# Dropping the intermediate store of the attention residual: layer-norm statistics travel with the routed rows, and the expert phase rebuilds the residual and scatters the finished sum

A Trainium2 kernel in raw Bass, reviewed for correctness before it was run.

## The reference

~~~python
import numpy as np
import jax
import jax.numpy as jnp
def _softmax(x, axis=-1):
    return jax.nn.softmax(x, axis=axis)
def _gelu(x):
    return jax.nn.gelu(x, approximate=True)
def _silu(x):
    return jax.nn.silu(x)
def _sigmoid(x):
    return jax.nn.sigmoid(x)
def _layernorm(x, axis=-1, eps=1e-05):
    m = jnp.mean(x, axis=axis, keepdims=True)
    v = jnp.var(x, axis=axis, keepdims=True)
    return (x - m) / jnp.sqrt(v + eps)
def _scatter_add(tgt, idx, src, axis=0):
    return tgt.at[idx].add(src)
def _segment_sum(src, seg, n):
    return jax.ops.segment_sum(src, seg, n)
kernel_name = 'mk_flamingo_gated_d1_seqx_r4_4ac406'
def setup_inputs(seed: int=0):
    np.random.seed(seed)
    _w = jnp.asarray
    def _rec_inputs():
        import jax
        import jax.numpy as jnp
        _rk = jax.random.key(seed)
        x = -0.0002928 + 1 * jax.random.normal(jax.random.fold_in(_rk, 1), (128, 128, 256), jnp.float32)
        _lenS = 128 - jax.random.randint(jax.random.fold_in(_rk, 7), (128,), 0, max(1, 128 // 4) + 1, jnp.int32)
        _lenS2 = 128 - jax.random.randint(jax.random.fold_in(_rk, 8), (128,), 0, max(1, 128 // 4) + 1, jnp.int32)
        _ctx_1024P = jax.random.normal(jax.random.fold_in(_rk, 11), (128, 16, 256), jnp.float32)
        _ctx_1024c = jax.random.dirichlet(jax.random.fold_in(_rk, 511), 0.3 * jnp.ones((16,), jnp.float32), (128, 128))
        _ctx_1024t = jnp.einsum('bsk,bkd->bsd', _ctx_1024c, _ctx_1024P)
        _ctx_1024t = _ctx_1024t * jax.lax.rsqrt(jnp.mean(jnp.square(_ctx_1024t)) + 1e-12) * 0.953939
        ctx_1024 = -1.39393e-06 + 0.999914 * (_ctx_1024t + 0.3 * jax.random.normal(jax.random.fold_in(_rk, 611), (128, 128, 256), jnp.float32))
        fside_Bx16xSxS2_0 = 9.80324e-05 + 1.00009 * jax.random.normal(jax.random.fold_in(_rk, 12), (128, 16, 128, 128), jnp.float32)
        _g = jax.random.normal(jax.random.fold_in(_rk, 9001), (2, 1), jnp.float32)
        _g = jnp.sign(_g) * jnp.maximum(jnp.abs(_g), 1.0) + (_g == 0) * 1.0
        g_xattn = _g[0]
        g_ffn = _g[1]
        return (x, ctx_1024, fside_Bx16xSxS2_0, g_xattn, g_ffn)
    x, ctx_1024, fside_Bx16xSxS2_0, g_xattn, g_ffn = _rec_inputs()
    def _L0_xattn_setup():
        import jax, jax.numpy as jnp
        import numpy as np
        HIDDEN = 256
        HEADS = 16
        D = HIDDEN // HEADS
        RANK = 8
        ALPHA = 16.0
        SCALING = ALPHA / RANK
        SCALE = D ** (-0.5)
        def _lora_proj(x, W, b, A, B):
            base = jnp.einsum('bsh,oh->bso', x, W) + b
            low = jnp.einsum('bsh,rh->bsr', x, A)
            return base + SCALING * jnp.einsum('bsr,or->bso', low, B)
        key = jax.random.key(seed)
        ks = jax.random.split(key, 20)
        Bt, S = (2, 512)
        inp = {'q': jax.random.normal(ks[0], (Bt, S, HIDDEN), dtype=jnp.float32), 'k': jax.random.normal(ks[1], (Bt, S, HIDDEN), dtype=jnp.float32), 'v': jax.random.normal(ks[2], (Bt, S, HIDDEN), dtype=jnp.float32), 'attn_bias': jax.random.normal(ks[3], (Bt, HEADS, S, S), dtype=jnp.float32)}
        sd = HIDDEN ** (-0.5)
        for i, name in enumerate(['q', 'k', 'v']):
            base = 4 + 4 * i
            inp[f'W{name}'] = jax.random.normal(ks[base + 0], (HIDDEN, HIDDEN), dtype=jnp.float32) * sd
            inp[f'b{name}'] = jnp.zeros((HIDDEN,), dtype=jnp.float32)
            inp[f'A{name}'] = jax.random.normal(ks[base + 1], (RANK, HIDDEN), dtype=jnp.float32) * sd
            inp[f'B{name}'] = jnp.zeros((HIDDEN, RANK), dtype=jnp.float32)
        return inp
    _L0_xattn_all = _L0_xattn_setup()
    _L0_xattn_in = {k: v for k, v in _L0_xattn_all.items() if k in ('Wq', 'bq', 'Aq', 'Bq', 'Wk', 'bk', 'Ak', 'Bk', 'Wv', 'bv', 'Av', 'Bv')}
    del _L0_xattn_all
    def _L0_ffn_setup():
        import jax, jax.numpy as jnp
        import numpy as np
        H = 256
        I = 256
        E = 8
        key = jax.random.key(seed)
        ks = jax.random.split(key, 8)
        s = 0.02
        x = jax.random.normal(ks[0], (4, 512, H), dtype=jnp.float32)
        Wg = jax.random.normal(ks[1], (H, E), dtype=jnp.float32) * s
        bg = jnp.zeros((E,), dtype=jnp.float32)
        W1 = jax.random.normal(ks[2], (E, H, I), dtype=jnp.float32) * s
        b1 = jnp.zeros((E, I), dtype=jnp.float32)
        W2 = jax.random.normal(ks[3], (E, I, H), dtype=jnp.float32) * s
        b2 = jnp.zeros((E, H), dtype=jnp.float32)
        return {'x': x, 'Wg': Wg, 'bg': bg, 'W1': W1, 'b1': b1, 'W2': W2, 'b2': b2}
    _L0_ffn_all = _L0_ffn_setup()
    _L0_ffn_in = {k: v for k, v in _L0_ffn_all.items() if k in ('Wg', 'bg', 'W1', 'b1', 'W2', 'b2')}
    del _L0_ffn_all
    return {'x': x, 'ctx_1024': ctx_1024, 'fside_Bx16xSxS2_0': fside_Bx16xSxS2_0, 'g_xattn': g_xattn, 'g_ffn': g_ffn, 'L0_xattn_Wq': _L0_xattn_in['Wq'], 'L0_xattn_bq': _L0_xattn_in['bq'], 'L0_xattn_Aq': _L0_xattn_in['Aq'], 'L0_xattn_Bq': _L0_xattn_in['Bq'], 'L0_xattn_Wk': _L0_xattn_in['Wk'], 'L0_xattn_bk': _L0_xattn_in['bk'], 'L0_xattn_Ak': _L0_xattn_in['Ak'], 'L0_xattn_Bk': _L0_xattn_in['Bk'], 'L0_xattn_Wv': _L0_xattn_in['Wv'], 'L0_xattn_bv': _L0_xattn_in['bv'], 'L0_xattn_Av': _L0_xattn_in['Av'], 'L0_xattn_Bv': _L0_xattn_in['Bv'], 'L0_ffn_Wg': _L0_ffn_in['Wg'], 'L0_ffn_bg': _L0_ffn_in['bg'], 'L0_ffn_W1': _L0_ffn_in['W1'], 'L0_ffn_b1': _L0_ffn_in['b1'], 'L0_ffn_W2': _L0_ffn_in['W2'], 'L0_ffn_b2': _L0_ffn_in['b2']}
def reference(x, ctx_1024, fside_Bx16xSxS2_0, g_xattn, g_ffn, L0_xattn_Wq, L0_xattn_bq, L0_xattn_Aq, L0_xattn_Bq, L0_xattn_Wk, L0_xattn_bk, L0_xattn_Ak, L0_xattn_Bk, L0_xattn_Wv, L0_xattn_bv, L0_xattn_Av, L0_xattn_Bv, L0_ffn_Wg, L0_ffn_bg, L0_ffn_W1, L0_ffn_b1, L0_ffn_W2, L0_ffn_b2):
    import jax
    import jax.numpy as jnp
    def _L0_xattn_ref(q, k, v, attn_bias, Wq, bq, Aq, Bq, Wk, bk, Ak, Bk, Wv, bv, Av, Bv):
        import jax, jax.numpy as jnp
        import numpy as np
        HIDDEN = 256
        HEADS = 16
        D = HIDDEN // HEADS
        RANK = 8
        ALPHA = 16.0
        SCALING = ALPHA / RANK
        SCALE = D ** (-0.5)
        def _lora_proj(x, W, b, A, B):
            base = jnp.einsum('bsh,oh->bso', x, W) + b
            low = jnp.einsum('bsh,rh->bsr', x, A)
            return base + SCALING * jnp.einsum('bsr,or->bso', low, B)
        Bt, S, _ = q.shape
        qh = _lora_proj(q, Wq, bq, Aq, Bq).reshape(Bt, S, HEADS, D)
        kh = _lora_proj(k, Wk, bk, Ak, Bk).reshape(Bt, S, HEADS, D)
        vh = _lora_proj(v, Wv, bv, Av, Bv).reshape(Bt, S, HEADS, D)
        scores = jnp.einsum('bqhd,bkhd->bhqk', qh * SCALE, kh) + attn_bias
        p = jax.nn.softmax(scores, axis=-1)
        out = jnp.einsum('bhqk,bkhd->bqhd', p, vh)
        return out.reshape(Bt, S, HEADS * D)
    def _L0_ffn_ref(x, Wg, bg, W1, b1, W2, b2):
        import jax, jax.numpy as jnp
        import numpy as np
        H = 256
        I = 256
        E = 8
        B, S, Hd = x.shape
        xf = x.reshape(-1, Hd)
        logits = xf @ Wg + bg
        gates = jax.nn.softmax(logits, axis=-1)
        idx = jnp.argmax(gates, axis=-1)
        h = jax.nn.gelu(jnp.einsum('th,ehi->tei', xf, W1) + b1, approximate=False)
        y = jnp.einsum('tei,eih->teh', h, W2) + b2
        out = jnp.take_along_axis(y, idx[:, None, None], axis=1)[:, 0, :]
        return out.reshape(B, S, Hd)
    x = x + jnp.tanh(g_xattn[0]) * _L0_xattn_ref(_layernorm(x, axis=-1), ctx_1024, ctx_1024, fside_Bx16xSxS2_0, L0_xattn_Wq, L0_xattn_bq, L0_xattn_Aq, L0_xattn_Bq, L0_xattn_Wk, L0_xattn_bk, L0_xattn_Ak, L0_xattn_Bk, L0_xattn_Wv, L0_xattn_bv, L0_xattn_Av, L0_xattn_Bv)
    x = x + jnp.tanh(g_ffn[0]) * _L0_ffn_ref(_layernorm(x, axis=-1), L0_ffn_Wg, L0_ffn_bg, L0_ffn_W1, L0_ffn_b1, L0_ffn_W2, L0_ffn_b2)
    return x
_drawn_inputs = setup_inputs
def setup_inputs(seed=0):
    import zlib
    import numpy as np
    out = dict(_drawn_inputs(seed))
    spreads = {'L0_xattn_bq': (0.0, 0.1),
     'L0_xattn_Bq': (0.0, 0.1),
     'L0_xattn_bk': (0.0, 0.8),
     'L0_xattn_Bk': (0.0, 0.1),
     'L0_xattn_bv': (0.0, 0.1),
     'L0_xattn_Bv': (0.0, 0.1),
     'L0_ffn_bg': (0.0, 0.1),
     'L0_ffn_b1': (0.0, 0.539),
     'L0_ffn_b2': (0.0, 0.1)}
    factors = {}
    for name, (base, spread) in spreads.items():
        noise = np.random.default_rng([zlib.crc32(name.encode()), seed]).standard_normal(out[name].shape)
        drawn = base * np.exp(spread * noise) if base else spread * noise
        out[name] = jnp.asarray(drawn.astype(out[name].dtype))
    for name, factor in factors.items():
        out[name] = (out[name] * factor).astype(out[name].dtype)
    return out
~~~

## The kernel before

This version passed the check below.

Parts that the change does not touch are left out, as marked.

~~~python
from contextlib import ExitStack
import concourse.bass as bass
from concourse import mybir
F32 = mybir.dt.float32
I32 = mybir.dt.int32
BF16 = mybir.dt.bfloat16
ALU = mybir.AluOpType
ACT = mybir.ActivationFunctionType
AX = mybir.AxisListType
P = 128
N = 128
HID = 256
KC = HID // P
HEADS = 16
D = HID // HEADS
RANK = 8
LORA = 16.0 / RANK
EXPERTS = 8
EPS = 1e-5
TOKENS = N * P
U = 8
FT = 256
HALVES = FT // P
TILES = 72
FU = 8
NO_TOKEN = 1 << 20
STRIDE = TOKENS + FT
DUMMY = EXPERTS * STRIDE
ROW = 272
KINDS = 2 * EXPERTS
CELL = 32
STRIP = 32
STRIPS = P // STRIP
C_ID, C_TRI, C_ONE, C_IOTA, C_BASE = 0, 128, 256, 384, 416
C_HALF = 448
C_ODD, C_EVEN = 449, 450
C_END = 451
R_M = 0
R_J = R_M + EXPERTS * (TOKENS // FT)
R_J256 = R_J + TILES * KINDS
R_A = R_J256 + TILES
R_E = R_A + KINDS
R_END = R_E + EXPERTS
class At:
    def __init__(self, i, k, width):
        self.i, self.k, self.width = i, k, width
    def slot(self, m):
        return self.k % m
    def n(self, mul=1, add=0):
        v = self.k * mul + add
        return self.i * (self.width * mul) + v
    def per(self, m, mul=1, add=0):
        v = (self.k // m) * mul + add
        return self.i * (self.width // m * mul) + v
    def minus(self, lag):
        return At(self.i, self.k - lag, self.width)
    def reached(self, least):
        return not isinstance(self.i, int) or self.i * self.width + self.k >= least
def run_steps(eng, first, last, width, loop_rounds, body):
# ... lines 60 to 67 left out
def flamingo_block(nc, x, ctx_in, bias, g_xattn, g_ffn, wqT, bq, aq, bqT, wkT, bk, ak, bkT, wvT, bv, av, bvT,
                   wg, bg, w1, w2, b2, consts, row_consts, ids_const, out):
    ctx = ExitStack()
    with ctx:
        def sb(name, shape, dt=F32):
            return ctx.enter_context(nc.sbuf_tensor(name, shape, dt))
        def sem(name):
            return ctx.enter_context(nc.semaphore(name))
        rows_dram = nc.dram_tensor("rows_dram", (DUMMY + FT, ROW), F32, kind="Internal").ap()
        b2_dram = nc.dram_tensor("b2_dram", (EXPERTS, 3, HID), BF16, kind="Internal").ap()
# ... lines 78 to 86 left out
        W = {w: sb(f"w{w}", [P, KC, HID]) for w in "qkv"}
        A = {w: sb(f"a{w}", [RANK, HID]) for w in "qkv"}
        B = {w: sb(f"b{w}", [RANK, HID]) for w in "qkv"}
# ... lines 90 to 104 left out
        XT = sb("XT", [P, 2, 2 * KC, 2 * P])
        QT = sb("QT", [P, 2, KC, 2 * P])
        KT = sb("KT", [P, 2, KC, 2, 2, P])
        V = sb("V", [P, 8, HEADS, CELL])
        PT = sb("PT", [P, 2, HEADS * P])
        OT = sb("OT", [P, HEADS // 4 * P])
        negmax = sb("negmax", [P, 2, HEADS])
        rden = sb("rden", [P, HEADS])
        x2n = sb("x2n", [P, 8, ROW])
        xn2, x2id = x2n[:, :, 0:HID], x2n[:, :, HID]
        x2 = sb("x2", [P, 8, HID])
        x2T = sb("x2T", [P, 2, KC, P])
        st, mv = sb("st", [P, 2, 6]), sb("mv", [P, 2, 2])
        ve, rs, shift = sb("ve", [P, 2, 1]), sb("rs", [P, 2, 1]), sb("shift", [P, 2, 1])
        L = sb("L", [P, 4, EXPERTS])
        lmax, key, pick = sb("lmax", [P, 4]), sb("key", [P, 4, EXPERTS]), sb("pick", [P, 4])
        OH = sb("OH", [P, 4, EXPERTS])
        CNT = sb("CNT", [P, 5, EXPERTS])
        where = sb("where", [P, 4, EXPERTS])
        slot_f = sb("slot_f", [P, 4])
        slot_i = sb("slot_i", [P, 2, 4], I32)
        cnt = sb("cnt", [1, EXPERTS])
        over = sb("over", [1, EXPERTS, TOKENS // FT])
# ... lines 128 to 139 left out
        xg = sb("xg", [P, 8, HALVES, ROW])
        w2_sb = old_sc[:, 0:4 * KC * HID].rearrange("p (s w) -> p s w", s=4)
        xgT = sb("xgT", [P, 2, KC, FT])
        hT = sb("hT", [P, 2, KC, FT])
        w1_sb = sb("w1_sb", [P, 4, KC * HID + KC])
        b2_sb = sb("b2_sb", [P, 4, HID], BF16)
        b2_all, b2_rest = sb("b2_all", [EXPERTS, HID]), sb("b2_rest", [EXPERTS, HID])
        b2_parts = sb("b2_parts", [EXPERTS, 3, HID], BF16)
        og = sb("og", [P, 2, HALVES, HID])
        bank = [ctx.enter_context(nc.psum_tensor(f"bank{i}", [P, 512], F32)) for i in range(8)]
        b_s, b_t = bank[0:4], bank[4:6]
        b_x, b_o = bank[6], bank[7]
        b_v, b_x2 = b_s[2], b_s[3]
        o_ps = b_o[:].rearrange("p (h c) -> p h c", c=CELL)
        log_ps = o_ps[:, 0, D + 4:D + 4 + EXPERTS]
        pos_ps = o_ps[:, 1:HEADS:4, D + 4:D + 4 + EXPERTS]
        s_set = sem("s_set")
        s_bv, bv_in, s_b2, b2_out = sem("s_bv"), sem("bv_in"), sem("s_b2"), sem("b2_out")
        vacant_ok, vacant_out, tail_out = sem("vacant_ok"), sem("vacant_out"), sem("tail_out")
# ... lines 159 to 164 left out
        xt_ready, xt_evac = sem("xt_ready"), sem("xt_evac")
        v_ready, v_evac = sem("v_ready"), sem("v_evac")
        q_ready, q_evac, k_ready, k_evac = sem("q_ready"), sem("q_evac"), sem("k_ready"), sem("k_evac")
        s_ready, s_used, max_ok, sub_ok = sem("s_ready"), sem("s_used"), sem("max_ok"), sem("sub_ok")
        tr_ready, pt_ready = sem("tr_ready"), sem("pt_ready")
        o_ready, y_ok = sem("o_ready"), sem("y_ok")
        ot_ready, ot_evac = sem("ot_ready"), sem("ot_evac")
        rden_ok, x2_ok = sem("rden_ok"), sem("x2_ok")
        x2_out = [sem(f"x2_out{i}") for i in range(8)]
        x2_kept = [sem(f"x2_kept{i}") for i in range(8)]
        x2t_ready, x2t_evac = sem("x2t_ready"), sem("x2t_evac")
        l_ok, lmax_ok, lt_ok, key_ok, pick_ok, oh_ok, cnt0_ok, cnt_ok = (
            sem(t) for t in ("l_ok", "lmax_ok", "lt_ok", "key_ok", "pick_ok", "oh_ok", "cnt0_ok", "cnt_ok"))
        id_ok = sem("id_ok")
        pos_ok, where_ok, slotf_ok, slot_ok = (sem(t) for t in ("pos_ok", "where_ok", "slotf_ok", "slot_ok"))
        c_ready, s_tab, tab_ok = sem("c_ready"), sem("s_tab"), sem("tab_ok")
        w1_in = [sem(f"w1_in{i}") for i in range(4)]
        w2_in = [sem(f"w2_in{i}") for i in range(4)]
        ids_ok = sem("ids_ok")
        xg_in = [sem(f"xg_in{i}") for i in range(8)]
        gt_ready, gt_evac, h_ready, h_ok, y_ready, og_ok = (
            sem(t) for t in ("gt_ready", "gt_evac", "h_ready", "h_ok", "y_ready", "og_ok"))
        og_out = [sem(f"og_out{i}") for i in range(2)]
        SETUP_DMAS = 21
        SETUP_OPS = 15
        x_seq = x.rearrange("(a n) s h -> n s (a h)", a=1)
        ctx_seq = ctx_in.rearrange("(a n) s h -> n s (a h)", a=1)
        bias_seq = bias.rearrange("n h q k -> n q h k")
        out_rows = out.rearrange("n s h -> (n s) h")
        LOOP = (2, N // U - 1)
        FIRST, LAST = -6, N + 8
        FLOOP = (1, TILES // FU - 1)
        FFIRST, FLAST = -3, TILES + 1
        block = ctx.enter_context(nc.Block())
        def seq(i, k, lag):
            t = At(i, k - lag, U)
            if isinstance(i, int) and not 0 <= i * U + k - lag < N:
                return None
            return t
        def tile(i, k, lag):
            t = At(i, k - lag, FU)
            if isinstance(i, int) and not 0 <= i * FU + k - lag < TILES:
# ... lines 207 to 212 left out
        def _(sp):
# ... lines 214 to 222 left out
            load(bq_col[:], bq)
            load(bk_col[:], bk)
            load(bv_row[:], bv)
            load(b2_all[:], b2)
            load(bg_all[:], bg.partition_broadcast(P))
            load(wg_sb[:], wg)
            load(g_raw[:, 0:1], g_xattn.partition_broadcast(P))
            load(g_raw[:, 1:2], g_ffn.partition_broadcast(P))
            load(cnt[:], bg)
            sp.wait_ge(vacant_ok, 2)
            sp.dma_start(rows_dram[DUMMY:DUMMY + FT, :].rearrange("(p a) r -> p (a r)", p=P),
                         vacant[:]).then_inc(vacant_out, 16)
            sp.wait_ge(s_setg, 3)
            sp.wait_ge(s_bv, 4)
            sp.dma_start(bv_rows[0:3, :], bv_parts[:].rearrange("o p h -> o (p h)")).then_inc(bv_in, 16)
            sp.wait_ge(s_setg, 4)
            sp.wait_ge(s_b2, 4)
            sp.dma_start(b2_dram, b2_parts[:]).then_inc(b2_out, 16)
            def step(i, k):
                t = seq(i, k, -6)
                if t:
                    if t.reached(4):
                        sp.wait_ge(xt_ready, t.n(1, -3))
                        sp.nop(nofuse=True)
                    sp.dma_start(ctx_sb[:, t.slot(4), :], ctx_seq[t.n()]).then_inc(ctx_inn[t.slot(4)], 16)
                done = seq(i, k, 2)
                if done:
                    sp.wait_ge(x2_ok, done.n(1, 1))
                    sp.nop(nofuse=True)
                    sp.dma_start(out[done.n()], x2[:, done.slot(8), :]).then_inc(x2_kept[done.slot(8)], 16)
                if t:
                    if t.reached(8):
                        sp.wait_ge(x2_ok, t.n(1, -7))
                        sp.nop(nofuse=True)
                        sp.wait_ge(xn_ok, t.n(1, -7))
                        sp.nop(nofuse=True)
                    sp.dma_start(x_sb[:, t.slot(8), :], x_seq[t.n()]).then_inc(x_in[t.slot(8)], 16)
                t = seq(i, k, -3)
                if t:
                    if t.reached(4):
                        sp.wait_ge(tr_ready, t.n(4, -12))
                        sp.nop(nofuse=True)
                    for h in range(0, HEADS, 8):
                        sp.dma_start(sc[:, t.slot(4), h * P:(h + 8) * P].rearrange("p (h k) -> p h k", h=8),
                                     bias_seq[t.n(), :, h:h + 8, :]).then_inc(bias_in[t.slot(4)], 16)
            run_steps(sp, FIRST, LAST, U, LOOP, step)
            for q in x2_out + x2_kept:
                sp.wait_ge(q, 16 * (N // 8))
            sp.wait_ge(vacant_out, 16)
            sp.wait_ge(b2_out, 16)
            sp.wait_ge(tab_ok, 1)
            def fstep(i, k):
                t = tile(i, k, -3)
                if t:
                    if t.reached(8):
                        sp.wait_ge(og_ok, t.n(1, -7))
                        sp.nop(nofuse=True)
                    if not isinstance(i, int):
# ... lines 281 to 296 left out
                if isinstance(i, int) and 0 <= k < EXPERTS:
                    first = sp.value_load(tail_i[0:1, k:k + 1], min_val=0, max_val=DUMMY - FT)
                    sp.dma_start(rows_dram[bass.ds(first, FT), :].rearrange("(p a) r -> p (a r)", p=P),
                                 vacant[:]).then_inc(tail_out, 16)
            run_steps(sp, FFIRST, FLAST, FU, FLOOP, fstep)
            for q in og_out:
                sp.wait_ge(q, 16 * HALVES * TILES // 2)
        @block.gpsimd
        def _(pool):
            nc.gpsimd.memset(x2n[:], 0.0).then_inc(s_setg, 1)
            nc.gpsimd.memset(V[:], 1.0).then_inc(s_setg, 1)
            nc.gpsimd.memset(bv_rows[:], 0.0).then_inc(s_setg, 1)
            nc.gpsimd.memset(b2_sb[:], 0.0).then_inc(s_setg, 1)
            pool.wait_ge(s_setd, SETUP_OPS)
            def subtract_max(t, h):
                pool.wait_ge(max_ok, t.n(2, h + 1))
                s = sc[:, t.slot(4), 1024 * h:1024 * h + 1024].rearrange("p (h k) -> p h k", h=8)
                m = negmax[:, t.slot(2), 8 * h:8 * h + 8].unsqueeze(2).broadcast_to([P, 8, P])
                nc.gpsimd.tensor_tensor(s, s, m, ALU.add).then_inc(sub_ok, 1)
            def step(i, k):
                cur = seq(i, k, 0)
# ... lines 318 to 321 left out
                if norms:
                    a, b = norms
                    here = At(i, k, U)
                    pool.wait_ge(ve_ok, here.n(1, 6))
                    if seq(i, k, -4):
                        pool.wait_ge(xn_ok, here.n(1, 5))
                    if seq(i, k, 3):
                        pool.wait_ge(xn2_ok, here.n(1, -2))
                    nc.gpsimd.tensor_tensor(rs[:, a:b, 0], ve[:, a:b, 0], minus_half.broadcast_to([P, b - a]),
                                            ALU.pow).then_inc(rs_ok, 1)
                t = seq(i, k, 9)
                if t:
                    pool.wait_ge(slot_ok, t.per(4, 1, 1))
                    pool.wait_ge(id_ok, t.per(4, 1, 1))
                    pool.wait_ge(xn2_ok, t.n(1, 1))
                    pool.nop(nofuse=True)
                    g, j = t.k // 4 % 2, t.slot(4)
                    nc.gpsimd.indirect_dma_start(
                        rows_dram, bass.IndirectOffsetOnAxis(ap=slot_i[:, g, j:j + 1], axis=0),
                        x2n[:, t.slot(8), :], None).then_inc(x2_out[t.slot(8)], 16)
            run_steps(pool, FIRST, LAST, U, LOOP, step)
            for q in x2_kept:
                pool.wait_ge(q, 16 * (N // 8))
            def fstep(i, k):
                t = tile(i, k, 2)
                if t:
                    pool.wait_ge(ids_ok, t.n(1, 1))
                    pool.wait_ge(og_ok, t.n(1, 1))
                    pool.nop(nofuse=True)
                    for a in range(HALVES):
                        nc.gpsimd.indirect_dma_start(
                            out_rows, bass.IndirectOffsetOnAxis(ap=ids[:, t.slot(8), a:a + 1], axis=0),
                            og[:, t.slot(2), a, :], None, bounds_check=TOKENS - 1, oob_is_err=False,
                            compute_op=ALU.add
                        ).then_inc(og_out[t.slot(2)], 16)
            run_steps(pool, FFIRST, FLAST, FU, FLOOP, fstep)
        @block.tensor
        def _(pe):
            mm = nc.tensor.matmul
            pe.wait_ge(s_set, 16 * SETUP_DMAS)
            for n, w in enumerate("qkv"):
                for c in range(KC):
                    ins = mm(bank[n][:, c * HID:(c + 1) * HID], A[w][:, c * P:(c + 1) * P], B[w][:],
# ... lines 365 to 368 left out
            def scores(t):
                pair, sq = t.k // 2 % 2, t.slot(2)
                if sq == 0:
                    pe.wait_ge(q_evac, t.per(2, 1, 1))
                    pe.wait_ge(k_evac, t.per(2, 1, 1))
                if t.reached(1):
                    pe.wait_ge(s_used, t.n(4))
# ... lines 376 to 399 left out
            def step(i, k):
# ... lines 401 to 422 left out
                if qry and qry.slot(2) == 0:
                    if qry.reached(2):
                        pe.wait_ge(k_evac, qry.per(2))
                    project("q", qry, 0, q_ready)
                if ky and ky.slot(2) == 0:
                    pe.wait_ge(q_evac, ky.per(2, 1, 1))
                    project("k", ky, KC, k_ready)
                if prev:
# ... lines 431 to 433 left out
                if old:
                    pe.wait_ge(x2_ok, old.n(1, 1))
                elif was_gate:
                    pe.wait_ge(l_ok, was_gate.n(1, 1))
# ... lines 438 to 464 left out
                if old:
# ... lines 466 to 471 left out
                    for c in range(KC):
                        ins = nc.tensor.transpose(b_x2[:, c * P:c * P + P],
                                                  xn2[:, old.slot(8), c * P:c * P + P], ident)
                    ins.then_inc(x2t_ready, 1)
                if nxt:
                    pe.wait_ge(xn_ok, nxt.n(1, 1))
                    pe.wait_ge(ctx_inn[nxt.slot(4)], nxt.per(4, 16, 16))
                    if nxt.reached(1):
                        pe.wait_ge(xt_evac, nxt.n())
# ... lines 481 to 490 left out
            pe.wait_ge(pos_ok, N // 4)
            mm(b_o[:, 0:EXPERTS], ones, CNT[:, 4, :], start=True, stop=True).then_inc(c_ready, 1)
            def fstep(i, k):
                t = tile(i, k, -1)
                if t:
                    pe.wait_ge(xg_in[t.slot(8)], t.per(8, 16, 16))
                    if t.reached(2):
                        pe.wait_ge(gt_evac, t.n(1, -1))
# ... lines 499 to 505 left out
                if t:
                    pe.wait_ge(gt_evac, t.n(1, 1))
                    pe.wait_ge(w1_in[t.slot(4)], t.per(4, 16, 16))
                    if t.reached(2):
                        pe.wait_ge(h_ok, t.n(1, -1))
# ... lines 511 to 517 left out
                if t:
                    pe.wait_ge(h_ok, t.n(1, 1))
                    pe.wait_ge(w2_in[t.slot(4)], t.per(4, 32, 32))
                    if t.reached(2):
                        pe.wait_ge(og_ok, t.n(1, -1))
                    for a in range(HALVES):
                        y_half = bank[6 + t.slot(2)][:, HID * a:HID * a + HID]
# ... lines 525 to 531 left out
        def _(act):
            act.wait_ge(s_set, 16 * SETUP_DMAS)
            nc.scalar.activation(tg[:], g_raw[:], ACT.Tanh).then_inc(s_seta, 1)
            act.wait_ge(s_setd, SETUP_OPS)
            act.wait_ge(s_setg, 2)
            def queries(t):
                pair = t.k // 2 % 2
                if t.reached(4):
                    act.wait_ge(s_ready, t.n(4, -8))
                for o in range(KC):
                    act.wait_ge(q_ready, t.per(2, KC, o + 1))
                    ins = nc.scalar.activation(QT[:, pair, o, :], b_s[o][:, 0:2 * P],
                                               ACT.Identity, bias=bq_col[:, o:o + 1])
                ins.then_inc(q_evac, 1)
            def keys(t):
                pair = t.k // 2 % 2
                if t.reached(4):
                    act.wait_ge(s_ready, t.n(4, -8))
                for o in range(KC):
                    act.wait_ge(k_ready, t.per(2, KC, o + 1))
                    for e in range(2):
                        ins = nc.scalar.activation(
                            KT[:, pair, o, :, e, :], b_s[o][:, 0:2 * P].rearrange("p (s k) -> p s k", s=2),
                            ACT.Identity, bias=bk_half[:, e, o:o + 1], scale=half_rows[e])
                ins.then_inc(k_evac, 1)
            def normalise(t, n, at, rows, dst, done, turned):
                act.wait_ge(shift_ok, at)
                if t.reached(2):
                    act.wait_ge(turned, t.n(1, -1))
                nc.scalar.activation(dst, rows, ACT.Identity, bias=shift[:, n, :],
                                     scale=rs[:, n, :]).then_inc(done, 1)
            def probs(t, q):
                act.wait_ge(tr_ready, t.n(4, q + 1))
                if q == 0 and t.reached(2):
                    act.wait_ge(ot_ready, t.n(1, -1))
                nc.scalar.activation(PT[:, t.slot(2), 512 * q:512 * q + 512], b_t[q % 2][:],
                                     ACT.Exp).then_inc(pt_ready, 1)
            def step(i, k):
                nxt, val, qry, ky, prev, fin, old = (seq(i, k, lag) for lag in (-4, -3, -2, -1, 1, 2, 3))
                if old:
                    normalise(old, 1, At(i, k, U).n(1, 5), x2[:, old.slot(8), :], xn2[:, old.slot(8), :], xn2_ok, x2t_ready)
                if nxt:
                    normalise(nxt, 0, At(i, k, U).n(1, 5), x_sb[:, nxt.slot(8), :], xn[:, nxt.slot(2), :], xn_ok, xt_ready)
                if fin:
                    act.wait_ge(ot_ready, fin.n(1, 1))
                    if fin.reached(1):
                        act.wait_ge(o_ready, fin.n())
                    nc.scalar.copy(OT[:], b_x[:]).then_inc(ot_evac, 1)
                if prev:
                    probs(prev, 0)
# ... lines 582 to 589 left out
                if val:
                    act.wait_ge(v_ready, val.n(1, 1))
                    if val.reached(8):
                        act.wait_ge(ot_ready, val.n(1, -7))
                    nc.scalar.copy(V[:, val.slot(8), :, 0:D],
                                   b_v[:, 0:HID].rearrange("p (h d) -> p h d", d=D)).then_inc(v_evac, 1)
                if old:
                    act.wait_ge(x2t_ready, old.n(1, 1))
                    if old.reached(2):
                        act.wait_ge(o_ready, old.n(1, 1))
                    nc.scalar.copy(x2T[:, old.slot(2)], b_x2[:, 0:HID].rearrange("p (c t) -> p c t", t=P)
                                   ).then_inc(x2t_evac, 1)
                if nxt:
                    pair, tok = nxt.k // 2 % 2, P * nxt.slot(2)
                    act.wait_ge(xt_ready, nxt.n(1, 1))
                    if nxt.reached(4):
                        act.wait_ge(k_ready, nxt.per(2, KC, -KC))
                    nc.scalar.copy(XT[:, pair, :, tok:tok + P],
                                   b_x[:].rearrange("p (c t) -> p c t", t=P)).then_inc(xt_evac, 1)
            run_steps(act, FIRST, LAST, U, LOOP, step)
            def fstep(i, k):
                t = tile(i, k, -1)
                if t:
                    act.wait_ge(gt_ready, t.n(1, 1))
                    if t.reached(2):
                        act.wait_ge(h_ready, t.n(1, -1))
                    nc.scalar.copy(xgT[:, t.slot(2)], bank[t.slot(2)][:].rearrange("p (c t) -> p c t", t=FT)
                                   ).then_inc(gt_evac, 1)
                t = tile(i, k, 0)
                if t:
                    act.wait_ge(h_ready, t.n(1, 1))
                    if t.reached(2):
                        act.wait_ge(y_ready, t.n(1, -1))
                    for o in range(KC):
                        ins = nc.scalar.activation(hT[:, t.slot(2), o, :],
# ... lines 625 to 629 left out
        def _(dve):
# ... lines 631 to 633 left out
            for n, w in enumerate("qkv"):
                nc.vector.scalar_tensor_tensor(out=W[w][:], in0=bank[n][:].rearrange("p (c h) -> p c h", c=KC),
                                               scalar=LORA, in1=W[w][:], op0=ALU.mult, op1=ALU.add).then_inc(s_setd, 1)
            nc.vector.memset(CNT[:], 0.0).then_inc(s_setd, 1)
            nc.vector.memset(zero16[:], 0.0).then_inc(s_setd, 1)
            nc.vector.memset(full[:], 0.0).then_inc(s_setd, 1)
            nc.vector.memset(vacant[:], 0.0).then_inc(vacant_ok, 1)
            dve.wait_ge(vacant_ok, 1)
            nc.vector.memset(vacant[:].rearrange("p (a r) -> p a r", a=HALVES)[:, :, HID], float(NO_TOKEN)
                             ).then_inc(vacant_ok, 1)
            dve.wait_ge(s_setg, 1)
            nc.vector.tensor_copy(x2id, ids8[:]).then_inc(s_setd, 1)
            dve.wait_ge(s_setd, 7)
            nc.vector.tensor_scalar(W["q"][:], W["q"][:], D ** -0.5, None, ALU.mult).then_inc(s_setd, 1)
            nc.vector.tensor_scalar(bq_col[:], bq_col[:], D ** -0.5, None, ALU.mult).then_inc(s_setd, 1)
            nc.vector.tensor_scalar(W["v"][:], W["v"][:], tg[:, 0:1], None, ALU.mult).then_inc(s_setd, 1)
            nc.vector.tensor_scalar(bv_row[:], bv_row[:], tg[0:1, 0:1], None, ALU.mult).then_inc(s_setd, 1)
            nc.vector.memset(top3[:], 0.0).then_inc(s_setd, 1)
            for e in range(2):
                nc.vector.tensor_scalar(bk_half[:, e, :], bk_col[:], half_rows[e], None, ALU.mult).then_inc(s_setd, 1)
            dve.wait_ge(s_setd, 14)
            nc.vector.memset(top3[0:3, :], 1.0).then_inc(s_setd, 1)
            dve.wait_ge(s_setd, SETUP_OPS)
            nc.vector.tensor_copy(bv_parts[:, 0, :], bv_row[:]).then_inc(s_bv, 1)
            dve.wait_ge(s_bv, 1)
            nc.vector.tensor_tensor(bv_rest[:], bv_row[:], bv_parts[:, 0, :], ALU.subtract).then_inc(s_bv, 1)
            dve.wait_ge(s_bv, 2)
            nc.vector.tensor_copy(bv_parts[:, 1, :], bv_rest[:]).then_inc(s_bv, 1)
            dve.wait_ge(s_bv, 3)
            nc.vector.tensor_tensor(bv_parts[:, 2, :], bv_rest[:], bv_parts[:, 1, :], ALU.subtract).then_inc(s_bv, 1)
            nc.vector.tensor_copy(b2_parts[:, 0, :], b2_all[:]).then_inc(s_b2, 1)
            dve.wait_ge(s_b2, 1)
            nc.vector.tensor_tensor(b2_rest[:], b2_all[:], b2_parts[:, 0, :], ALU.subtract).then_inc(s_b2, 1)
            dve.wait_ge(s_b2, 2)
            nc.vector.tensor_copy(b2_parts[:, 1, :], b2_rest[:]).then_inc(s_b2, 1)
            dve.wait_ge(s_b2, 3)
            nc.vector.tensor_tensor(b2_parts[:, 2, :], b2_rest[:], b2_parts[:, 1, :], ALU.subtract).then_inc(s_b2, 1)
            def add_bias(t, q):
                if q == 0:
                    dve.wait_ge(bias_in[t.slot(4)], t.per(4, 32, 32))
                dve.wait_ge(s_ready, t.n(4, q + 1))
                s = sc[:, t.slot(4), 512 * q:512 * q + 512]
                nc.vector.tensor_tensor(s, b_s[q][:], s, ALU.add).then_inc(s_used, 1)
            def row_max(t, h):
                dve.wait_ge(s_used, t.n(4, 2 * h + 2))
                if h == 0 and t.reached(2):
                    dve.wait_ge(sub_ok, t.n(2, -2))
                nc.vector.tensor_reduce(
                    negmax[:, t.slot(2), 8 * h:8 * h + 8],
                    sc[:, t.slot(4), 1024 * h:1024 * h + 1024].rearrange("p (h k) -> p h k", h=8),
                    AX.X, ALU.max, negate=True).then_inc(max_ok, 1)
            def stats(t, n):
                if t and n == 0:
                    dve.wait_ge(x_in[t.slot(8)], t.per(8, 16, 16))
                    nc.vector.bn_stats(st[:, 0, :], x_sb[:, t.slot(8), :]).then_inc(st_ok[0], 1)
                if t and n == 1:
                    dve.wait_ge(x2_ok, t.n(1, 1))
                    nc.vector.bn_stats(st[:, 1, :], x2[:, t.slot(8), :]).then_inc(st_ok[1], 1)
            def aggregate(t, n):
                if t:
                    dve.wait_ge(st_ok[n], t.n(1, 1))
                    dve.nop(nofuse=True)
                    nc.vector.bn_aggr(mv[:, n, :], st[:, n, :]).then_inc(mv_ok[n], 1)
            def pick_experts(t):
                g = t.per(4, 1, 1)
                dve.wait_ge(l_ok, t.n(1, 1))
                nc.vector.tensor_reduce(lmax[:], L[:], AX.X, ALU.max).then_inc(lmax_ok, 1)
# ... lines 701 to 704 left out
                nc.vector.scalar_tensor_tensor(out=key[:], in0=key[:], scalar=float(2 * EXPERTS), in1=iota,
                                               op0=ALU.mult, op1=ALU.add).then_inc(key_ok, 1)
                dve.wait_ge(key_ok, g)
                nc.vector.tensor_reduce(pick[:], key[:], AX.X, ALU.min).then_inc(pick_ok, 1)
# ... lines 709 to 714 left out
                for j in range(4):
                    nc.vector.tensor_tensor(CNT[:, j + 1, :], CNT[:, j, :], OH[:, j, :], ALU.add).then_inc(cnt_ok, 1)
                    dve.wait_ge(cnt_ok, t.per(4, 4, j + 1))
            def list_slots(t):
                g = t.per(4, 1, 1)
                dve.wait_ge(pos_ok, g)
                nc.vector.tensor_tensor(where[:], where[:], OH[:], ALU.mult).then_inc(where_ok, 1)
                dve.wait_ge(where_ok, g)
                nc.vector.tensor_reduce(slot_f[:], where[:], AX.X, ALU.add).then_inc(slotf_ok, 1)
                dve.wait_ge(slotf_ok, g)
                nc.vector.tensor_copy(slot_i[:, t.k // 4 % 2, :], slot_f[:]).then_inc(slot_ok, 1)
                h = t.slot(8) - 3
                nc.vector.tensor_scalar(x2id[:, h:h + 4], x2id[:, h:h + 4], float(8 * P), None, ALU.add).then_inc(id_ok, 1)
            def step(i, k):
                cur, done, gate, ahead = seq(i, k, 0), seq(i, k, 2), seq(i, k, 4), seq(i, k, -5)
# ... lines 730 to 732 left out
                    pick_experts(grp)
                if was_grp and was_grp.slot(4) == 3:
                    list_slots(was_grp)
                norms = norms_at(i, k - 1)
                if norms:
                    a, b = norms
                    dve.wait_ge(rs_ok, here.n(1, 5))
                    nc.vector.scalar_tensor_tensor(out=shift[:, a:b, 0], in0=mv[:, a:b, 0], scalar=-1.0,
                                                   in1=rs[:, a:b, 0], op0=ALU.mult, op1=ALU.mult).then_inc(shift_ok, 1)
                if cur:
                    add_bias(cur, 0)
                    add_bias(cur, 1)
                    row_max(cur, 0)
                    add_bias(cur, 2)
                    add_bias(cur, 3)
                    row_max(cur, 1)
                if here.reached(2) and (gate or done or grp):
                    dve.wait_ge(o_ready, here.n(1, -1))
                    if gate:
                        if gate.slot(4) == 0 and gate.reached(4):
                            dve.wait_ge(oh_ok, gate.per(4))
                        nc.vector.tensor_tensor(L[:, gate.slot(4), :], log_ps, bg_all[:], ALU.add).then_inc(l_ok, 1)
                    if grp and grp.slot(4) == 3:
                        nc.vector.tensor_tensor(where[:], pos_ps, ebase, ALU.add).then_inc(pos_ok, 1)
                    if done:
                        nc.vector.reciprocal(rden[:], o_ps[:, :, D]).then_inc(rden_ok, 1)
                        stats(ahead, 0)
                        dve.wait_ge(rden_ok, done.n(1, 1))
                        y = o_ps[:, :, 0:D]
                        nc.vector.tensor_tensor(y, y, rden[:].unsqueeze(2).broadcast_to([P, HEADS, D]),
                                                ALU.mult).then_inc(y_ok, 1)
                        aggregate(ahead, 0)
                        dve.wait_ge(y_ok, done.n(1, 1))
                        if done.reached(8):
                            dve.wait_ge(x2_out[done.slot(8)], done.per(8, 16))
                            dve.wait_ge(x2_kept[done.slot(8)], done.per(8, 16))
                        nc.vector.tensor_tensor(x2[:, done.slot(8), :].rearrange("p (h d) -> p h d", d=D), y,
                                                x_sb[:, done.slot(8), :].rearrange("p (h d) -> p h d", d=D),
                                                ALU.add).then_inc(x2_ok, 1)
                if not done:
                    stats(ahead, 0)
                    aggregate(ahead, 0)
                stats(done, 1)
                aggregate(done, 1)
                norms = norms_at(i, k)
                if norms:
# ... lines 779 to 781 left out
                    if done:
                        dve.wait_ge(mv_ok[1], done.n(1, 1))
                    nc.vector.tensor_scalar(ve[:, a:b, 0], mv[:, a:b, 1], EPS, None, ALU.add).then_inc(ve_ok, 1)
            run_steps(dve, FIRST, LAST, U, LOOP, step)
            made = [0]
# ... lines 787 to 790 left out
            M = TOKENS // FT
# ... lines 792 to 818 left out
            link(nc.vector.tensor_tensor(v_f[:], v_f[:], e16_f[:], ALU.subtract))
            link(nc.vector.tensor_copy(tile_e[:], v_f[:]))
            nc.vector.tensor_copy(tile_b[:], b_f[:]).then_inc(tab_ok, 1)
            def fstep(i, k):
                t = tile(i, k, 2)
                if t:
                    dve.wait_ge(y_ready, t.n(1, 1))
                    if t.reached(2):
                        dve.wait_ge(og_out[t.slot(2)], t.per(2, 16 * HALVES))
                    nc.vector.tensor_scalar(og[:, t.slot(2)].rearrange("p a h -> p (a h)"), bank[6 + t.slot(2)][:],
                                            tg[:, 1:2], None, ALU.mult).then_inc(og_ok, 1)
                t = tile(i, k, -1)
                if t:
                    dve.wait_ge(xg_in[t.slot(8)], t.per(8, 16, 16))
                    nc.vector.tensor_copy(ids[:, t.slot(8), :], xg[:, t.slot(8), :, HID]).then_inc(ids_ok, 1)
            run_steps(dve, FFIRST, FLAST, FU, FLOOP, fstep)
def kernel(**inputs):
    import numpy as np
    import concourse.bacc as bacc
    from concourse.bass_utils import run_bass_kernel_spmd
    a = {k: np.ascontiguousarray(v) for k, v in inputs.items()}
    def chunks(m):
        return np.ascontiguousarray(m.reshape(KC, P, -1).transpose(1, 0, 2))
    arrays = {
        "x": a["x"], "ctx_in": a["ctx_1024"], "bias": a["fside_Bx16xSxS2_0"],
# ... lines 844 to 869 left out
    c[:, C_IOTA:C_IOTA + 32] = np.tile(np.arange(EXPERTS), 4)
    c[:, C_BASE:C_BASE + 32] = np.tile(np.arange(EXPERTS) * STRIDE, 4)
    r = np.zeros((1, R_END), np.float32)
    r[0, R_M:R_J] = np.tile((np.arange(TOKENS // FT) + 1) * FT, EXPERTS)
# ... lines 874 to 883 left out
    aps = [nc.dram_tensor(f"in_{n}", arrays[n].shape, mybir.dt.from_np(arrays[n].dtype), kind="ExternalInput").ap()
           for n in order]
    out = nc.dram_tensor("out_0", (N, P, HID), F32, kind="ExternalOutput").ap()
# ... lines 887 to 890 left out
~~~

## The change

The first phase no longer writes `x2` to `out`, and the expert phase no longer accumulates into `out` by DMA. Each routed row in `rows_dram` now carries its layer-norm scale and shift beside the token id. The expert phase rebuilds `x2` as (xn2 − shift) / rs, adds tanh(g)·y in one vector instruction, and scatters each finished row once. With its DMA reader gone, `x2` shrinks from eight slots to two.

~~~diff
--- before.py
+++ after.py
@@ -110,13 +110,14 @@
         OT = sb("OT", [P, HEADS // 4 * P])
         negmax = sb("negmax", [P, 2, HEADS])
         rden = sb("rden", [P, HEADS])
         x2n = sb("x2n", [P, 8, ROW])
-        xn2, x2id = x2n[:, :, 0:HID], x2n[:, :, HID]
-        x2 = sb("x2", [P, 8, HID])
+        xn2, x2id, x2ln = x2n[:, :, 0:HID], x2n[:, :, HID], x2n[:, :, HID + 1:HID + 3]
+        x2 = sb("x2", [P, 2, HID])
         x2T = sb("x2T", [P, 2, KC, P])
         st, mv = sb("st", [P, 2, 6]), sb("mv", [P, 2, 2])
-        ve, rs, shift = sb("ve", [P, 2, 1]), sb("rs", [P, 2, 1]), sb("shift", [P, 2, 1])
+        ve, ln = sb("ve", [P, 2, 1]), sb("ln", [P, 2, 2])
+        rs, shift = ln[:, :, 0:1], ln[:, :, 1:2]
         L = sb("L", [P, 4, EXPERTS])
         lmax, key, pick = sb("lmax", [P, 4]), sb("key", [P, 4, EXPERTS]), sb("pick", [P, 4])
         OH = sb("OH", [P, 4, EXPERTS])
         CNT = sb("CNT", [P, 5, EXPERTS])
@@ -145,8 +146,10 @@
         b2_sb = sb("b2_sb", [P, 4, HID], BF16)
         b2_all, b2_rest = sb("b2_all", [EXPERTS, HID]), sb("b2_rest", [EXPERTS, HID])
         b2_parts = sb("b2_parts", [EXPERTS, 3, HID], BF16)
         og = sb("og", [P, 2, HALVES, HID])
+        x2g = sb("x2g", [P, 2, HALVES, HID])
+        inv = sb("inv", [P, 8, HALVES])
         bank = [ctx.enter_context(nc.psum_tensor(f"bank{i}", [P, 512], F32)) for i in range(8)]
         b_s, b_t = bank[0:4], bank[4:6]
         b_x, b_o = bank[6], bank[7]
         b_v, b_x2 = b_s[2], b_s[3]
@@ -170,18 +173,17 @@
         o_ready, y_ok = sem("o_ready"), sem("y_ok")
         ot_ready, ot_evac = sem("ot_ready"), sem("ot_evac")
         rden_ok, x2_ok = sem("rden_ok"), sem("x2_ok")
         x2_out = [sem(f"x2_out{i}") for i in range(8)]
-        x2_kept = [sem(f"x2_kept{i}") for i in range(8)]
         x2t_ready, x2t_evac = sem("x2t_ready"), sem("x2t_evac")
         l_ok, lmax_ok, lt_ok, key_ok, pick_ok, oh_ok, cnt0_ok, cnt_ok = (
             sem(t) for t in ("l_ok", "lmax_ok", "lt_ok", "key_ok", "pick_ok", "oh_ok", "cnt0_ok", "cnt_ok"))
-        id_ok = sem("id_ok")
+        id_ok, ln_ok = sem("id_ok"), sem("ln_ok")
         pos_ok, where_ok, slotf_ok, slot_ok = (sem(t) for t in ("pos_ok", "where_ok", "slotf_ok", "slot_ok"))
         c_ready, s_tab, tab_ok = sem("c_ready"), sem("s_tab"), sem("tab_ok")
         w1_in = [sem(f"w1_in{i}") for i in range(4)]
         w2_in = [sem(f"w2_in{i}") for i in range(4)]
-        ids_ok = sem("ids_ok")
+        ids_ok, inv_ok, x2g_ok = sem("ids_ok"), sem("inv_ok"), sem("x2g_ok")
         xg_in = [sem(f"xg_in{i}") for i in range(8)]
         gt_ready, gt_evac, h_ready, h_ok, y_ready, og_ok = (
             sem(t) for t in ("gt_ready", "gt_evac", "h_ready", "h_ok", "y_ready", "og_ok"))
         og_out = [sem(f"og_out{i}") for i in range(2)]
@@ -228,9 +230,9 @@
             load(wg_sb[:], wg)
             load(g_raw[:, 0:1], g_xattn.partition_broadcast(P))
             load(g_raw[:, 1:2], g_ffn.partition_broadcast(P))
             load(cnt[:], bg)
-            sp.wait_ge(vacant_ok, 2)
+            sp.wait_ge(vacant_ok, 3)
             sp.dma_start(rows_dram[DUMMY:DUMMY + FT, :].rearrange("(p a) r -> p (a r)", p=P),
                          vacant[:]).then_inc(vacant_out, 16)
             sp.wait_ge(s_setg, 3)
             sp.wait_ge(s_bv, 4)
@@ -244,13 +246,8 @@
                     if t.reached(4):
                         sp.wait_ge(xt_ready, t.n(1, -3))
                         sp.nop(nofuse=True)
                     sp.dma_start(ctx_sb[:, t.slot(4), :], ctx_seq[t.n()]).then_inc(ctx_inn[t.slot(4)], 16)
-                done = seq(i, k, 2)
-                if done:
-                    sp.wait_ge(x2_ok, done.n(1, 1))
-                    sp.nop(nofuse=True)
-                    sp.dma_start(out[done.n()], x2[:, done.slot(8), :]).then_inc(x2_kept[done.slot(8)], 16)
                 if t:
                     if t.reached(8):
                         sp.wait_ge(x2_ok, t.n(1, -7))
                         sp.nop(nofuse=True)
@@ -265,9 +262,9 @@
                     for h in range(0, HEADS, 8):
                         sp.dma_start(sc[:, t.slot(4), h * P:(h + 8) * P].rearrange("p (h k) -> p h k", h=8),
                                      bias_seq[t.n(), :, h:h + 8, :]).then_inc(bias_in[t.slot(4)], 16)
             run_steps(sp, FIRST, LAST, U, LOOP, step)
-            for q in x2_out + x2_kept:
+            for q in x2_out:
                 sp.wait_ge(q, 16 * (N // 8))
             sp.wait_ge(vacant_out, 16)
             sp.wait_ge(b2_out, 16)
             sp.wait_ge(tab_ok, 1)
@@ -333,16 +330,15 @@
                 if t:
                     pool.wait_ge(slot_ok, t.per(4, 1, 1))
                     pool.wait_ge(id_ok, t.per(4, 1, 1))
                     pool.wait_ge(xn2_ok, t.n(1, 1))
+                    pool.wait_ge(ln_ok, t.n(1, 1))
                     pool.nop(nofuse=True)
                     g, j = t.k // 4 % 2, t.slot(4)
                     nc.gpsimd.indirect_dma_start(
                         rows_dram, bass.IndirectOffsetOnAxis(ap=slot_i[:, g, j:j + 1], axis=0),
                         x2n[:, t.slot(8), :], None).then_inc(x2_out[t.slot(8)], 16)
             run_steps(pool, FIRST, LAST, U, LOOP, step)
-            for q in x2_kept:
-                pool.wait_ge(q, 16 * (N // 8))
             def fstep(i, k):
                 t = tile(i, k, 2)
                 if t:
                     pool.wait_ge(ids_ok, t.n(1, 1))
@@ -350,10 +346,9 @@
                     pool.nop(nofuse=True)
                     for a in range(HALVES):
                         nc.gpsimd.indirect_dma_start(
                             out_rows, bass.IndirectOffsetOnAxis(ap=ids[:, t.slot(8), a:a + 1], axis=0),
-                            og[:, t.slot(2), a, :], None, bounds_check=TOKENS - 1, oob_is_err=False,
-                            compute_op=ALU.add
+                            og[:, t.slot(2), a, :], None, bounds_check=TOKENS - 1, oob_is_err=False
                         ).then_inc(og_out[t.slot(2)], 16)
             run_steps(pool, FFIRST, FLAST, FU, FLOOP, fstep)
         @block.tensor
         def _(pe):
@@ -555,8 +550,10 @@
                             ACT.Identity, bias=bk_half[:, e, o:o + 1], scale=half_rows[e])
                 ins.then_inc(k_evac, 1)
             def normalise(t, n, at, rows, dst, done, turned):
                 act.wait_ge(shift_ok, at)
+                if n == 1 and t.reached(8):
+                    act.wait_ge(x2_out[t.slot(8)], t.per(8, 16))
                 if t.reached(2):
                     act.wait_ge(turned, t.n(1, -1))
                 nc.scalar.activation(dst, rows, ACT.Identity, bias=shift[:, n, :],
                                      scale=rs[:, n, :]).then_inc(done, 1)
@@ -568,9 +565,9 @@
                                      ACT.Exp).then_inc(pt_ready, 1)
             def step(i, k):
                 nxt, val, qry, ky, prev, fin, old = (seq(i, k, lag) for lag in (-4, -3, -2, -1, 1, 2, 3))
                 if old:
-                    normalise(old, 1, At(i, k, U).n(1, 5), x2[:, old.slot(8), :], xn2[:, old.slot(8), :], xn2_ok, x2t_ready)
+                    normalise(old, 1, At(i, k, U).n(1, 5), x2[:, old.slot(2), :], xn2[:, old.slot(8), :], xn2_ok, x2t_ready)
                 if nxt:
                     normalise(nxt, 0, At(i, k, U).n(1, 5), x_sb[:, nxt.slot(8), :], xn[:, nxt.slot(2), :], xn_ok, xt_ready)
                 if fin:
                     act.wait_ge(ot_ready, fin.n(1, 1))
@@ -639,8 +636,10 @@
             nc.vector.memset(full[:], 0.0).then_inc(s_setd, 1)
             nc.vector.memset(vacant[:], 0.0).then_inc(vacant_ok, 1)
             dve.wait_ge(vacant_ok, 1)
             nc.vector.memset(vacant[:].rearrange("p (a r) -> p a r", a=HALVES)[:, :, HID], float(NO_TOKEN)
+                             ).then_inc(vacant_ok, 1)
+            nc.vector.memset(vacant[:].rearrange("p (a r) -> p a r", a=HALVES)[:, :, HID + 1], 1.0
                              ).then_inc(vacant_ok, 1)
             dve.wait_ge(s_setg, 1)
             nc.vector.tensor_copy(x2id, ids8[:]).then_inc(s_setd, 1)
             dve.wait_ge(s_setd, 7)
@@ -687,9 +686,9 @@
                     dve.wait_ge(x_in[t.slot(8)], t.per(8, 16, 16))
                     nc.vector.bn_stats(st[:, 0, :], x_sb[:, t.slot(8), :]).then_inc(st_ok[0], 1)
                 if t and n == 1:
                     dve.wait_ge(x2_ok, t.n(1, 1))
-                    nc.vector.bn_stats(st[:, 1, :], x2[:, t.slot(8), :]).then_inc(st_ok[1], 1)
+                    nc.vector.bn_stats(st[:, 1, :], x2[:, t.slot(2), :]).then_inc(st_ok[1], 1)
             def aggregate(t, n):
                 if t:
                     dve.wait_ge(st_ok[n], t.n(1, 1))
                     dve.nop(nofuse=True)
@@ -738,8 +737,14 @@
                     a, b = norms
                     dve.wait_ge(rs_ok, here.n(1, 5))
                     nc.vector.scalar_tensor_tensor(out=shift[:, a:b, 0], in0=mv[:, a:b, 0], scalar=-1.0,
                                                    in1=rs[:, a:b, 0], op0=ALU.mult, op1=ALU.mult).then_inc(shift_ok, 1)
+                    was_done = seq(i, k, 3)
+                    if was_done:
+                        if was_done.reached(8):
+                            dve.wait_ge(x2_out[was_done.slot(8)], was_done.per(8, 16))
+                        dve.wait_ge(shift_ok, here.n(1, 5))
+                        nc.vector.tensor_copy(x2ln[:, was_done.slot(8), :], ln[:, 1, :]).then_inc(ln_ok, 1)
                 if cur:
                     add_bias(cur, 0)
                     add_bias(cur, 1)
                     row_max(cur, 0)
@@ -762,12 +767,11 @@
                         nc.vector.tensor_tensor(y, y, rden[:].unsqueeze(2).broadcast_to([P, HEADS, D]),
                                                 ALU.mult).then_inc(y_ok, 1)
                         aggregate(ahead, 0)
                         dve.wait_ge(y_ok, done.n(1, 1))
-                        if done.reached(8):
-                            dve.wait_ge(x2_out[done.slot(8)], done.per(8, 16))
-                            dve.wait_ge(x2_kept[done.slot(8)], done.per(8, 16))
-                        nc.vector.tensor_tensor(x2[:, done.slot(8), :].rearrange("p (h d) -> p h d", d=D), y,
+                        if done.reached(2):
+                            dve.wait_ge(xn2_ok, done.n(1, -1))
+                        nc.vector.tensor_tensor(x2[:, done.slot(2), :].rearrange("p (h d) -> p h d", d=D), y,
                                                 x_sb[:, done.slot(8), :].rearrange("p (h d) -> p h d", d=D),
                                                 ALU.add).then_inc(x2_ok, 1)
                 if not done:
                     stats(ahead, 0)
@@ -824,14 +828,27 @@
                 if t:
                     dve.wait_ge(y_ready, t.n(1, 1))
                     if t.reached(2):
                         dve.wait_ge(og_out[t.slot(2)], t.per(2, 16 * HALVES))
-                    nc.vector.tensor_scalar(og[:, t.slot(2)].rearrange("p a h -> p (a h)"), bank[6 + t.slot(2)][:],
-                                            tg[:, 1:2], None, ALU.mult).then_inc(og_ok, 1)
+                    dve.wait_ge(x2g_ok, t.n(HALVES, HALVES))
+                    nc.vector.scalar_tensor_tensor(out=og[:, t.slot(2)].rearrange("p a h -> p (a h)"),
+                                                   in0=bank[6 + t.slot(2)][:], scalar=tg[:, 1:2],
+                                                   in1=x2g[:, t.slot(2)].rearrange("p a h -> p (a h)"),
+                                                   op0=ALU.mult, op1=ALU.add).then_inc(og_ok, 1)
                 t = tile(i, k, -1)
                 if t:
                     dve.wait_ge(xg_in[t.slot(8)], t.per(8, 16, 16))
                     nc.vector.tensor_copy(ids[:, t.slot(8), :], xg[:, t.slot(8), :, HID]).then_inc(ids_ok, 1)
+                    nc.vector.reciprocal(inv[:, t.slot(8), :], xg[:, t.slot(8), :, HID + 1]).then_inc(inv_ok, 1)
+                t = tile(i, k, 1)
+                if t:
+                    dve.wait_ge(inv_ok, t.n(1, 1))
+                    if t.reached(2):
+                        dve.wait_ge(og_ok, t.n(1, -1))
+                    for a in range(HALVES):
+                        nc.vector.tensor_scalar(x2g[:, t.slot(2), a, :], xg[:, t.slot(8), a, 0:HID],
+                                                xg[:, t.slot(8), a, HID + 2:HID + 3], inv[:, t.slot(8), a:a + 1],
+                                                ALU.subtract, ALU.mult).then_inc(x2g_ok, 1)
             run_steps(dve, FFIRST, FLAST, FU, FLOOP, fstep)
 def kernel(**inputs):
     import numpy as np
     import concourse.bacc as bacc
~~~

## The check

The check is the build for the chip, then a run in the instruction-level simulator with its race detector on. The run must end, and the outputs must be finite and agree with the reference within bounds. The ways it can end:

A. it passes
B. a data race: two accesses to the same memory (SBUF, PSUM or DRAM) that nothing orders, a PSUM bank conflict among them
C. a semaphore race: a wait that different increments can meet, or an increment or clear that is not ordered with a wait and can change what the wait sees
D. deadlock or hang: instructions wait on each other for ever, whether the build finds the cycle, the simulator stops, or the run times out
E. NaN or inf turns up in an output or on the way
F. wrong values: finite, but they differ from the reference by more than the check allows
G. a read of memory that was never written or still holds another tile's data, or an access out of bounds
H. the build refuses the kernel: no space, an operand or instruction that the hardware rules do not allow, or a check of the builder such as low-precision accumulation
I. the chip stops the program with an error

## The review, before the run

**x2, now two slots.** DVE writes token n at step n+2. The readers are `bn_stats` on DVE in the same step and ACT `normalise` at step n+3. Reuse is guarded by `dve.wait_ge(xn2_ok, done.n(1, -1))`, a count of n−1, so tokens 0..n−2 are normalised. This adds no cycle: Pool's rs at step n+1 already waits for `xn2_ok` ≥ n−1, and DVE waits for that rs before it reaches this point. `bn_stats` of n−2 is closed by the `st_ok` wait in `aggregate`.

**x2n against the scatter still reading it.** The old `x2_out` wait before the `x2` write is gone. Three writers need it.
- ACT waits `x2_out[t.slot(8)] >= t.per(8, 16)`, which is 16·(n//8), every earlier scatter of the slot. Negative `t.k` inside the loop floors correctly.
- The DVE `x2ln` copy waits for the same value at step n+3.
- `list_slots` edits the id column and `slot_i`. It runs after gating, which is at lag 4 or later, so the lag-3 waits for all four tokens precede it.

Scatter n−8 is issued at Pool step n+1. The new waits sit at step n+3, against n+2 before, so they are looser and no deadlock appears. Scatter n needs `xn2_ok` and `ln_ok`, so one DMA per `x2_out` semaphore is in flight.

**ln (rs and shift interleaved).** Pool writes rs, and DVE waits `rs_ok` before it writes shift. The copy then waits `shift_ok` at `here.n(1, 5)`. The first shift is at step −4, so step k has made k+5 increments, which matches.

The next overwrite of rs by Pool waits `ve_ok` of step k, which DVE issues after the copy. Pool does not wait on `ln_ok`, so this order rests on in-order completion on DVE. The earlier version appears to rely on the same thing: SP reloads `xg` on `og_ok` while the `ids` copy reads it earlier on DVE. The following shift write is ordered through `ve_ok`, Pool and `rs_ok`.

`was_done` is nested in `if norms`. `norms_at(i, k-1)` covers the token done at k−1, which is `was_done`, so `ln_ok` gets all 128 increments.

**Padding rows.** A zero scale would give inf in `reciprocal`. `vacant` gets 1.0 at HID+1, and SP waits `vacant_ok` 3, the sum of its three memsets. Tail rows and the dummy tile therefore rebuild to 0. Their ids are out of range and dropped.

**Expert phase counts.** At DVE step k the order is og(k−2), ids and inv(k+1), x2g(k−1).
- og waits `x2g_ok` ≥ 2n+2, exactly two increments per tile, made one step before.
- x2g waits `inv_ok` ≥ n+1, and `og_ok` ≥ n−1 frees its slot from tile n−2.
- SP reloads an `xg` slot at `og_ok` ≥ t−7. Tile t−8's og follows its x2g, so the new reads are finished; `inv` reuse follows from the same chain through `xg_in`.
- The last x2g falls at step 72 and the last og at 73, both within FLAST.

**out.** Every token owns one slot, so each row is written once with no initial contents needed. Parallel plain scatters already occur in `rows_dram`. Removing `x2_kept` leaves no earlier writer of `out` to wait for.

**Operands and space.** Both pointer scalars of the new `tensor_scalar` are fp32 [P,1]. The fused `scalar_tensor_tensor` has one PSUM input, which the Trainium skill's PSUM page allows (at most one tensor input from PSUM for VectorE). `x2` frees 6 KiB per partition; `x2g` and `inv` take about 4 KiB.

**Numerics.** (xn2 − shift)·(1/rs) uses the very rs and shift that ACT applied. The error is a few fp32 roundings. Routing sees the same xn2 as before.

**Least trusted.** The `xg` load is in lines not shown and must bring columns HID+1 and HID+2. The scatter and the vacant writes use whole 272-column rows, so a whole-row load is likely. Second is the `ln` read, ordered only by DVE program order and the later `ve_ok`.

Chances: A 84%, B 5%, C 1%, D 2%, E 1%, F 3%, G 2%, H 2%, I 0%.

Forecast: A

## The result

The version passed the check.

## An earlier try

An earlier version of this change produced NaN or inf:

~~~text
NonfiniteError: inv has 72 nonfinite elements, 56.25%
~~~

From that version to this one:

~~~diff
--- before.py
+++ after.py
@@ -225,19 +225,19 @@
             load(bq_col[:], bq)
             load(bk_col[:], bk)
             load(bv_row[:], bv)
             load(b2_all[:], b2)
             load(bg_all[:], bg.partition_broadcast(P))
             load(wg_sb[:], wg)
             load(g_raw[:, 0:1], g_xattn.partition_broadcast(P))
             load(g_raw[:, 1:2], g_ffn.partition_broadcast(P))
             load(cnt[:], bg)
-            sp.wait_ge(vacant_ok, 2)
+            sp.wait_ge(vacant_ok, 3)
             sp.dma_start(rows_dram[DUMMY:DUMMY + FT, :].rearrange("(p a) r -> p (a r)", p=P),
                          vacant[:]).then_inc(vacant_out, 16)
             sp.wait_ge(s_setg, 3)
             sp.wait_ge(s_bv, 4)
             sp.dma_start(bv_rows[0:3, :], bv_parts[:].rearrange("o p h -> o (p h)")).then_inc(bv_in, 16)
             sp.wait_ge(s_setg, 4)
             sp.wait_ge(s_b2, 4)
             sp.dma_start(b2_dram, b2_parts[:]).then_inc(b2_out, 16)
             def step(i, k):
@@ -632,18 +632,20 @@
                 nc.vector.scalar_tensor_tensor(out=W[w][:], in0=bank[n][:].rearrange("p (c h) -> p c h", c=KC),
                                                scalar=LORA, in1=W[w][:], op0=ALU.mult, op1=ALU.add).then_inc(s_setd, 1)
             nc.vector.memset(CNT[:], 0.0).then_inc(s_setd, 1)
             nc.vector.memset(zero16[:], 0.0).then_inc(s_setd, 1)
             nc.vector.memset(full[:], 0.0).then_inc(s_setd, 1)
             nc.vector.memset(vacant[:], 0.0).then_inc(vacant_ok, 1)
             dve.wait_ge(vacant_ok, 1)
             nc.vector.memset(vacant[:].rearrange("p (a r) -> p a r", a=HALVES)[:, :, HID], float(NO_TOKEN)
                              ).then_inc(vacant_ok, 1)
+            nc.vector.memset(vacant[:].rearrange("p (a r) -> p a r", a=HALVES)[:, :, HID + 1], 1.0
+                             ).then_inc(vacant_ok, 1)
             dve.wait_ge(s_setg, 1)
             nc.vector.tensor_copy(x2id, ids8[:]).then_inc(s_setd, 1)
             dve.wait_ge(s_setd, 7)
             nc.vector.tensor_scalar(W["q"][:], W["q"][:], D ** -0.5, None, ALU.mult).then_inc(s_setd, 1)
             nc.vector.tensor_scalar(bq_col[:], bq_col[:], D ** -0.5, None, ALU.mult).then_inc(s_setd, 1)
             nc.vector.tensor_scalar(W["v"][:], W["v"][:], tg[:, 0:1], None, ALU.mult).then_inc(s_setd, 1)
             nc.vector.tensor_scalar(bv_row[:], bv_row[:], tg[0:1, 0:1], None, ALU.mult).then_inc(s_setd, 1)
             nc.vector.memset(top3[:], 0.0).then_inc(s_setd, 1)
             for e in range(2):
~~~

## Why

**Padding rows: the place two runs decide.** The new `nc.vector.reciprocal(inv[:, t.slot(8), :], xg[:, t.slot(8), :, HID + 1])` runs on every row of every tile, real or padding. Padding rows come from `vacant`, stored to the dummy region at set-up and to each expert's tail in the expert phase.

In the earlier try `vacant` was zero everywhere but column `HID`, so the scale column was 0 and its reciprocal was inf. The simulator reported "inv has 72 nonfinite elements, 56.25%". The passing version adds one memset of 1.0 at `HID + 1` and raises the wait to `sp.wait_ge(vacant_ok, 3)`; nothing else differs.

The padding ids are `NO_TOKEN` = 1048576, above `TOKENS - 1` = 16383. The scatter drops them through `bounds_check=TOKENS - 1, oob_is_err=False`. The inf was therefore never due to reach `out` from those rows; the failure was reported on `inv`, on the way.

The wait value matters too. Three memsets raise `vacant_ok`, so a wait for 2 would let the DMA read `vacant` while the third memset may still be writing. That slip is not run.

**x2n while its scatter still reads it.** The old wait on `x2_out` before the `x2` write is gone, because `x2` no longer shares that slot's lifetime. Two writers now wait themselves: ACT with `act.wait_ge(x2_out[t.slot(8)], t.per(8, 16))`, and the `x2ln` copy with `dve.wait_ge(x2_out[was_done.slot(8)], was_done.per(8, 16))`. For token n the count is 16·(n//8), which covers every earlier scatter of the slot. The id edit in `list_slots` follows in DVE order. Leaving out either wait would let a row change under its scatter; not run.

**x2 in two slots.** `dve.wait_ge(xn2_ok, done.n(1, -1))` asks for n−1 normalised tokens, so token n−2, the last occupant, has been read by ACT. DVE's own `bn_stats` read is closed by `aggregate`.

**ln.** The copy waits `shift_ok` at `here.n(1, 5)`, which counts the shift of its own step. Pool's next write of `rs` waits for `ve_ok`, which DVE raises after the copy in program order. Pool does not wait there for the copy's own `ln_ok`; the race detector accepted this.

**x2g, inv and og.** `dve.wait_ge(x2g_ok, t.n(HALVES, HALVES))` asks for 2n+2, two increments per tile. DVE issues x2g of tile n at step n+1 and og at step n+2, so the wait is met by earlier code. `dve.wait_ge(og_ok, t.n(1, -1))` frees the x2g slot from tile n−2. SP reloads an `xg` slot only once tile n−8's og is done, and that og follows its x2g.

**out.** With `compute_op=ALU.add` removed, the scatter needs no earlier contents of `out`. Keeping the accumulate while dropping the first-phase store would have read rows never written; not run.

**Numerics.** (xn2 − shift)·(1/rs) inverts the affine step with the same `rs` and `shift` that ACT used, so only fp32 rounding is lost. The pass shows this is within bounds on these inputs.

**Not settled.** 72 is 56.25% of 128, while one `inv` write covers 256 elements; the message does not say which elements were counted or which tile came first. The `xg` load itself is in lines left out. Rows with a mean large against their spread, where `xn2` is small beside `shift` and the subtraction rounds away its low digits, were not run.

## On a chip

The `x2ln` copy reads `ln` with nothing but Vector program order and a later instruction's `ve_ok` between it and Pool's overwrite, and a simulator pass leaves open whether that holds on the chip; this rests on the code. The Trainium skill's PSUM page calls the VectorE queue strict FIFO, but nothing shown measures this exact pair. No timing was shown for the plain scatter against the accumulating one.

## The review in hindsight

The forecast was right, and the step that decided it was the paragraph on padding rows: "A zero scale would give inf in `reciprocal`. `vacant` gets 1.0 at HID+1, and SP waits `vacant_ok` 3, the sum of its three memsets." That is exactly the difference between the earlier try, which gave nonfinite values in `inv`, and the version that passed.

The review also took up the removed `x2_out` wait and asked which writers still needed it, then matched two of them to a wait with a count of 16·(n//8) and the third, `list_slots`, to its place after those waits in DVE order. The two-slot `x2`, the `x2g_ok` count of 2n+2 and the `ln_ok` total of 128 were worked out the same way, and the pass agrees with all of them.

It named the `ln` read as resting on DVE order before `ve_ok` and said why, instead of claiming a wait on `ln_ok` that is not there. Its precedent for that order, the `ids` copy against the `xg` reload, was given only as an appearance, which is fair, since part of SP's code is left out. No real flaw shows.

## What to carry to other kernels

When a change adds a reciprocal, log or division over padded rows, check what the padding holds in the column it reads; dropping those rows at the final store does not help, because a nonfinite intermediate already fails the check. When the padding needs one more write, check that the wait of the buffer's reader covers that write too, as here, where the write raises the semaphore that the buffer's reader waits on and the reader's wait rises by the same count. When a buffer loses a reader and its wait goes, list every other buffer that the wait was also protecting and find the line that protects it now.
